# A change to a kernel

A Trainium2 kernel in raw Bass. Each change is traced through the code before it is run; then its result is given, and at the end why.

## The inputs

The reference program's inputs, by name, type and shape:

~~~text
x: float32 [6250, 128]
src: int32 [200000]
dst: int32 [200000]
edge_attr_64: float32 [200000, 64]
L0_gnn_W_e: float32 [64, 128]
L0_gnn_b_e: float32 [128]
L0_gnn_eps: float32 [1]
L0_gnn_W1: float32 [128, 256]
L0_gnn_b1: float32 [256]
L0_gnn_gamma: float32 [256]
L0_gnn_beta: float32 [256]
L0_gnn_W2: float32 [256, 128]
L0_gnn_b2: float32 [128]
L1_gnn_W0: float32 [128, 128]
L1_gnn_b0: float32 [128]
L1_gnn_W1: float32 [128, 128]
L1_gnn_b1: float32 [128]
L1_gnn_W2: float32 [128, 128]
L1_gnn_b2: float32 [128]
~~~

## The kernel

This version passes the check below. Parts that the changes do not touch are left out, as marked.

~~~python
from contextlib import ExitStack
import concourse.bass as bass
from concourse import mybir
F32 = mybir.dt.float32
F32R = mybir.dt.float32r
BF16 = mybir.dt.bfloat16
F16 = mybir.dt.float16
U8 = mybir.dt.uint8
U16 = mybir.dt.uint16
I32 = mybir.dt.int32
ALU = mybir.AluOpType
ACT = mybir.ActivationFunctionType
AX_X = mybir.AxisListType.X
P = 128
J = 8
GE = P * J
W = 72
R = 4
D = 20
DP = D // 4
HP = 4
HQ = HP // 2
ROWP = HP + 2
XB = 5
RB = 32
LB = 4
RE = 2
RING = 5
BEHIND = 2
TAKEN = 4
SLOTS = 3
FLAG_STEP = 20
PC = 7
CB = 25
BY_DVE = 4
WIDE = 2
TOP12 = -4096
MAGIC = 12582912.0
NIBBLES = 0x0F0F
ONE_BITS = 127 * 2.0 ** 23
FIELD_BITS = 4 * 2.0 ** 23
FREE_COL = 500
DIAG_AT = 16
DIAG = 184
IN_TABLE = "the tables hold offsets of these banks and blocks, made from node numbers below N"
def cdiv(a, b):
    return -(-a // b)
def build(nc, E, x_flat, x_rows, x_cols, src_slots, src_chunks, dst_rows, dst_slots, dst_chunks, edge_cols, we_rows, par_cols,
          w1_rows, w2_rows, wg_rows, b2_row, out):
    N, F = out.shape
    FE = edge_cols.shape[1]
    H = w1_rows.shape[1]
    NT = cdiv(N, P)
    NP = NT * P
    NL = N - (NT - 1) * P
    KW = cdiv(N, W)
    NA = max(NP, KW * W) + W
    G = cdiv(E, GE)
    GF = E // GE
    REST = E - GF * GE
    TP = REST // J
    G1 = G - P
    CH = G * J
    NCHK = cdiv(E, P)
    HC = NT * DP
    HB = NT * D
    NBLK = cdiv(N, D)
    LOOPS = NBLK * D
    NPR = cdiv(E, 2 * P)
    PIECES = NT // PC
    NCB = cdiv(NBLK, CB)
    LASTC = N - CB * D * (NCB - 1)
    NB = cdiv(N, 512)
    NB4 = cdiv(NT, 4)
    NB8 = cdiv(NT, 8)
    assert G == GF + 1 and REST % P == P // 2 and NBLK * D <= NP and 2 * HP == J and NT % PC == 0 and 2 * HC <= FREE_COL and F == P
    assert FE == P // 2 and H == 2 * P and 0 < G1 < P and CH - NCHK == XB and GF * J < NCHK <= CH and J == 8 and RB % J == 0
    hws = nc.dram_tensor("hws_scratch", (NP, F), F32)
    x1s = nc.dram_tensor("x1_spill", (NP, F), F32)
    tscr = nc.dram_tensor("table_scratch", (2 * P, 4 * HP), I32)
    adj = nc.dram_tensor("adjacency", (P, NBLK + 8, HB), U8)
    with ExitStack() as ctx:
        def sb(name, shape, dt=F32):
            return ctx.enter_context(nc.sbuf_tensor(name, shape, dt))
        def sem(name):
            return ctx.enter_context(nc.semaphore(name))
        def here():
            return cdiv(nc.sbuf_base, 32) * 32
        ones = sb("ones", [P, P])
        ones_b = sb("ones_b", [P, P], BF16)
        ident = sb("ident", [P, P])
        iota_w = sb("iota_w", [P, W])
        pid = sb("pid", [P, 1])
        one_eps = sb("one_eps", [P, 1])
        tiny = sb("tiny", [P, 1])
        diagonal = sb("diagonal", [P, DIAG], F16)
        we = sb("we", [FE + 1, F])
        w1 = sb("w1", [P, H])
        w2 = sb("w2", [P, 2, F])
        wg = sb("wg", [P, 3, F])
        par = sb("par", [P, 10])
        cols = par[:, 0:6]
        bg = par[:, 6:9]
        b2r = sb("b2r", [P, F])
        flag = sb("flag", [P, 4])
        sums = sb("sums", [1, 1])
        flag_i = sb("flag_i", [1, 2], I32)
        csum = sb("csum", [P, 2, NCB * PIECES])
        dinv_c = sb("dinv_c", [P, NT])
        stats = sb("stats", [P, NT, 6])
        stat2 = sb("stat2", [P, 2, NB, 6])
        mv = sb("mv", [P, NT, 2])
        rstd = sb("rstd", [P, NT])
        shift = sb("shift", [P, NT])
        bn = sb("bn", [P, 2, 4])
        gmm = sb("gmm", [P, 2, 3])
        blocks = sb("blocks", [P, 2, ROWP + HP])
        pairid = sb("pairid", [P, 2, ROWP])
        over = sb("over", [P, 2, ROWP])
        small = sb("small", [P, 3, 2, HP])
        fin = sb("fin", [P, 2, HP])
        back = sb("back", [P, 2, HP])
        second = sb("second", [P, 2, ROWP])
        odd = sb("odd", [P, 2, HP])
        bank = sb("bank", [P, 2, 3 * HP + HQ])
        round_of = sb("round_of", [P, 2, 3 * HP + HQ])
        basei = sb("basei", [1, G], I32)
        dead_at = here()
        iota_c = sb("iota_c", [P, 2 * HC], F16)
        idx = sb("idx", [P, G, J], I32)
        rel = sb("rel", [P, G, J])
        key = sb("key", [P, CH])
        scale = sb("scale", [P, CH])
        low2 = sb("low2", [P, CH], F16)
        work = sb("work", [P, 9574])
        xn_at = here()
        xn = sb("xn", [P, NT, F])
        dead_end = nc.sbuf_base
        acc_at = here()
        acc = sb("acc", [P, 2, NA])
        z_at = here()
        z = sb("z", [P, 2, NP])
        hT = z[:, 0, :]
        dinv_r = acc[:, 1, 0:NP]
        zf = z[:, :, :].rearrange("p a n -> p (a n)")
        gath = work[:, 0:R * J * F].rearrange("p (r j f) -> p r j f", r=R, j=J)
        eaT = work[:, 4096:4096 + RE * J * P].rearrange("p (r j e) -> p r j e", r=RE, j=J)
        onehot = sb("onehot", [P, 2, J, W])
        dst_r = zf[:, 0:4 * ROWP * P].rearrange("p (t c e) -> p t c e", t=2, c=ROWP).bitcast(I32)
        dst_c = zf[:, 3072:3072 + CH].bitcast(I32)
        src_c = zf[:, 4640:4640 + CH].bitcast(I32)
        dst_s = zf[:, 6208:6208 + CH].rearrange("p (g j) -> p g j", j=J).bitcast(I32)
        ten_f = zf[:, 0:CH]
        ten_c = zf[:, 0:CH].bitcast(I32)
        unit_c = zf[:, 7776:7776 + CH].bitcast(I32)
        spare_c = dst_c
        scale_i = scale[:, :].bitcast(I32)
        raw_hi = ten_c
        diag = zf[:, 9856:9856 + 2 * P].rearrange("p (t e) -> p t e", t=2)
        tabi = zf[:, 10112:10112 + 8 * HP].rearrange("p (t k) -> p t k", t=2).bitcast(I32)
        tab = zf[0:3, 10192:10192 + G * 3 * HP].bitcast(I32)
        hot = zf[:, 0:RB * HC].bitcast(BF16).rearrange("p (r n) -> p r n", r=RB)
        lows = zf[:, RB * HC:RB * HC + LB * J * P // 2].bitcast(BF16).rearrange("p (s q n) -> p s q n", s=LB, q=J)
        full_at = 4096 + RE * J * P
        full = work[:, full_at:full_at + SLOTS * 2 * HC].bitcast(U16).rearrange("p (s b h n) -> p s b h n", s=SLOTS, b=2, h=2)
        taken_at = full_at + SLOTS * 2 * HC
        taken = work[:, taken_at:taken_at + TAKEN * 2 * HC].bitcast(I32).rearrange("p (s n) -> p s n", s=TAKEN)
        taken_low = taken.bitcast(U16).rearrange("p s (b n two) -> p s b n two", b=2, two=2)[:, :, :, :, 0]
        assert taken_at + TAKEN * 2 * HC <= 9574 and RB * HC + LB * J * P // 2 <= 10112
        wide_at = dead_at
        rowt_at = cdiv(wide_at + WIDE * PC * CB * D * 4, 32) * 32
        halves_at = rowt_at + 2 * 2 * 2048
        halves = nc.alloc_sbuf_tensor_at("halves", [P, 2, NT, F], F32R, offset=halves_at)
        rowt = nc.alloc_sbuf_tensor_at("rowt", [P, 2, 512], F32, offset=rowt_at)
        cut = nc.alloc_sbuf_tensor_at("cut", [P, 2, 512], F32, offset=rowt_at + 4096)
        wide = nc.alloc_sbuf_tensor_at("wide", [P, WIDE, PC, CB * D], F32R, offset=wide_at)
        counts = [nc.alloc_sbuf_tensor_at(f"counts{i}", [P, CB, HB], U8, offset=at)
                  for i, at in enumerate((acc_at, z_at + NP * 4))]
        x1b = z[:, 1, :].rearrange("p (t f) -> p t f", t=NT)
        assert halves_at + 2 * NT * F * 4 <= dead_end and CB * HB <= NP * 4
        psE0 = ctx.enter_context(nc.psum_tensor("psE0", [P, J, P], F32))
        psA = ctx.enter_context(nc.psum_tensor("psA", [P, 5, 512], F32))
        psS = ctx.enter_context(nc.psum_tensor("psS", [P, 512], F32))
        psT0 = psA[:, 4, :]
        psE = [psE0, psA[:, 0:2, :].rearrange("p b (a e) -> p (b a) e", e=P)]
        psT = [psT0, psA[:, 2, :]]
        ring = psA[:, :, :].rearrange("p b n -> p (b n)")
        win = psS[:, 0:2 * W].rearrange("p (a w) -> p a w", a=2)
        x_in = sem("x_in")
        idx_in = sem("idx_in")
        cols_in = sem("cols_in")
        dst_in = sem("dst_in")
        slots_in = sem("slots_in")
        chunks_in = sem("chunks_in")
        we_in = sem("we_in")
        cols_par_in = sem("cols_par_in")
        base_ok = sem("base_ok")
        base_mm = sem("base_mm")
        par_in = sem("par_in")
        const_ok = sem("const_ok")
        passed = sem("passed")
        step = sem("step")
        ident_ok = sem("ident_ok")
        eps_ok = sem("eps_ok")
        bad_ok = sem("bad_ok")
        low_ok = sem("low_ok")
        rel_ok = sem("rel_ok")
        col_mm = sem("col_mm")
        agg0_ok = sem("agg0_ok")
        deg0_ok = sem("deg0_ok")
        tab_ok = sem("tab_ok")
        tab_out = sem("tab_out")
        tab_in = sem("tab_in")
        tab_read = sem("tab_read")
        ea_in = [sem(f"ea_in{i}") for i in range(RE)]
        rows_in = [sem(f"rows_in{i}") for i in range(R)]
        edge_mm = sem("edge_mm")
        sum_ok = sem("sum_ok")
        msg_ok = sem("msg_ok")
        hot_ok = sem("hot_ok")
        win_mm = sem("win_mm")
        win_added = sem("win_added")
        chunk_ok = sem("chunk_ok")
        chunk_mm = sem("chunk_mm")
        evac_ok = sem("evac_ok")
        apart_ok = sem("apart_ok")
        stored = [sem(f"stored{i}") for i in range(SLOTS)]
        mlp_mm = sem("mlp_mm")
        z_ok = sem("z_ok")
        bn_ok = sem("bn_ok")
        y_ok = sem("y_ok")
        o_mm = sem("o_mm")
        o_ok = sem("o_ok")
        x1_ok = sem("x1_ok")
        x1_out = sem("x1_out")
        x1_back = sem("x1_back")
        ln_stat = sem("ln_stat")
        ln_var = sem("ln_var")
        ln_dev = sem("ln_dev")
        ln_inv = sem("ln_inv")
        ln_ok = sem("ln_ok")
        bias_ok = sem("bias_ok")
        dev_c = sem("dev_c")
        dev_r = sem("dev_r")
        inv_r = sem("inv_r")
        var_ok = sem("var_ok")
        dev_ok = sem("dev_ok")
        col_ok = sem("col_ok")
        root_ok = sem("root_ok")
# ... lines 250 to 270 left out
        N_CONST = 8
        N_PAR = 4
        POOLE = [mybir.EngineType.Pool]
        SPE = [mybir.EngineType.SP]
        ACTE = [mybir.EngineType.Activation]
        PEE = [mybir.EngineType.PE]
        DVEE = [mybir.EngineType.DVE]
        STEP_E, STEP_O, STEP_C, STEP_V, STEP_S = range(5)
        def number(engines, ap, low, high):
            return nc.values_load(ap, engines=engines, min_val=low, max_val=high,
                                  skip_runtime_bounds_check_because=IN_TABLE)
        def numbers(engines, ap, low, high):
            return nc.values_load_multi_w_load_instructions(ap, engines=engines, min_val=low, max_val=high,
                                                            skip_runtime_bounds_check_because=IN_TABLE)[1]
        def apart(eng):
            eng.sem_inc(passed, 1)
        def either(eng, engines, k, general_path):
            eng.wait_ge(flag_ok, k + 1)
            general = number(engines, flag_i[0:1, k:k + 1], 0, 1)
            with eng.If(general):
                general_path(eng)
            with eng.Else():
                apart(eng)
        def size(g):
            return P if g < GF else TP
        def unit(lay, b, c):
            return (lay * NCB + b) * PIECES + c
        def alone(q):
            return WIDE <= q % (NCB * PIECES) < PIECES
        def shares_ve(q):
            return sum(not alone(k) for k in range(q + 1))
        def ready_after(c):
            return min((PC * c + PC - 1) // 4 + 1, NB4 - 1)
        def blocks_in(b):
            return min(CB, NBLK - CB * b)
        def widen(q, b, t0, t1):
            nb = blocks_in(b)
            to = wide[:, q % WIDE, t0:t1, 0:nb * D].rearrange("p a (k d) -> p a k d", d=D // 2)
            c = q % PIECES
            fro = of_sources(b_slot(q), 0, nb, PC * c + t0, PC * c + t1).rearrange("p k (a d) -> p a k d", d=D // 2)
            return to, fro
        def of_sources(slot, k0, k1, t0, t1):
            return counts[slot][:, k0:k1, :].rearrange("p k (h n) -> p (k h) n", h=2)[:, :, t0 * (D // 2):t1 * (D // 2)]
        def b_slot(q):
            return (q // PIECES) % 2
        def load_ea(sp, g):
            if g >= RE:
                sp.wait_ge(edge_mm, g - RE + 1)
            sp.dma_start(eaT[0:FE, g % RE, :, :], edge_cols[g, :, :, :]).then_inc(ea_in[g % RE], 16)
        sem_s = {n: sem("s_" + n) for n in ("idx", "dst", "rel", "zero", "cols", "agg0", "stage", "ea", "rows", "prod",
                                              "sum", "msg", "relk", "hot", "mm", "done")}
        sem_g = {n: sem("g_" + n) for n in ("idx", "dst", "rel", "turn0", "h0", "hw", "row", "table", "self", "acc0", "stage", "rows",
                                              "relk", "hot", "mm", "done", "scaled", "h")}
        g_relk = sb("g_relk", [P, J])
        g_stage = sb("g_stage", [P, J], I32)
        g_dst = key[:, :].rearrange("p (g j) -> p g j", j=J).bitcast(I32)
        g_rows = gath[:, 0, :, :]
        def general_index_loads(sp, sems, with_src):
            sp.dma_start(g_dst, dst_slots[:, :, :]).then_inc(sems["dst"], 16)
            if with_src:
                sp.dma_start(idx[:, :, :], src_slots[:, :, :]).then_inc(sems["idx"], 16)
        def general_groups(eng, body):
            with eng.Fori(0, GF) as g:
                body(g, P)
            body(GF, TP)
        def general_stage(act, sems, at, g, n):
            act.wait_ge(sems["done"], at * KW + g * KW + 1)
            act.activation(g_stage[0:n, :], idx[0:n, bass.ds(g, 1), :].rearrange("p a j -> p (a j)"), ACT.Copy
                           ).then_inc(sems["stage"], 1)
        def general_gather(gp, sems, table, at, g, n):
            gp.wait_ge(sems["stage"], at + g + 1)
            apart(gp)
            for j in range(J):
                gp.indirect_dma_start(g_rows[0:n, j, :], None, table, bass.IndirectOffsetOnAxis(ap=g_stage[0:n, j:j + 1], axis=0)
                                      ).then_inc(sems["rows"], 16)
        def general_window_mm(pe, sems, at, g, n, degrees):
            with pe.Fori(0, KW) as k:
                pe.wait_ge(sems["hot"], at * KW + g * KW + k + 1)
                pe.wait_ge(sems["done"], at * KW + g * KW + k + 1)
                for j in range(J):
                    mm = pe.matmul(psS[:, 0:W], g_rows[0:n, j, :], onehot[0:n, 0, j, :], start=(j == 0), stop=(j == J - 1))
                if degrees:
                    high = onehot[0:n, 0, :, :].bitcast(BF16).rearrange("p j (w h) -> p j w h", h=2)
                    for j in range(J):
                        mm = pe.matmul(psS[:, W:2 * W], ones_b[0:n, :], high[:, j, :, 1], start=(j == 0), stop=(j == J - 1))
                mm.then_inc(sems["mm"], 1)
# ... lines 357 to 371 left out
        def general_sum_sp(sp):
            general_index_loads(sp, sem_s, False)
            sp.wait_ge(win_added, G)
            sp.dma_start(acc[:, 0, 0:NP], x_cols[:, :]).then_inc(sem_s["cols"], 16)
            def body(g, n):
                sp.wait_ge(sem_s["done"], g * KW + 1)
                part = edge_cols[bass.ds(g, 1), :, :, :].rearrange("a k j p -> k (a j p)")
                sp.dma_start(eaT[0:FE, 0, :, :].rearrange("k j p -> k (j p)"), part).then_inc(sem_s["ea"], 16)
            general_groups(sp, body)
        def general_sum_pool(gp):
            general_groups(gp, lambda g, n: general_gather(gp, sem_s, x_flat[:, :], 0, g, n))
        def general_sum_act(act):
            def body(g, n):
                general_stage(act, sem_s, 0, g, n)
                act.wait_ge(sem_s["sum"], g + 1)
                act.activation(g_rows[0:n, :, :], g_rows[0:n, :, :], ACT.Relu).then_inc(sem_s["msg"], 1)
            general_groups(act, body)
        def general_sum_pe(pe):
            def body(g, n):
                pe.wait_ge(sem_s["ea"], 16 * g + 16)
                for j in range(J):
                    mm = pe.matmul(psE0[0:n, j, :], eaT[0:FE + 1, 0, j, 0:n], we[:, :], start=True, stop=True)
                mm.then_inc(sem_s["prod"], 1)
                pe.wait_ge(sem_s["msg"], g + 1)
                apart(pe)
                general_window_mm(pe, sem_s, 0, g, n, True)
            general_groups(pe, body)
            pe.wait_ge(sem_s["done"], G * KW + 1)
# ... lines 400 to 411 left out
            def body(g, n):
                ve.wait_ge(sem_s["rows"], 16 * J * g + 16 * J)
                ve.wait_ge(sem_s["prod"], g + 1)
                ve.tensor_tensor(g_rows[0:n, :, :], psE0[0:n, :, :], g_rows[0:n, :, :], ALU.add).then_inc(sem_s["sum"], 1)
                ve.wait_ge(sem_s["done"], g * KW + 1)
                general_window_add(ve, sem_s, 0, g, n, True)
            general_groups(ve, body)
            ve.wait_ge(sem_s["done"], G * KW + 1)
        def general_layers_sp(sp):
            general_index_loads(sp, sem_g, True)
            for lay in range(3):
                for b in range(NB4):
                    n = min(4, NT - 4 * b)
                    sp.wait_ge(sem_g["row"], lay * NB4 + (b + 1))
                    sp.dma_start(hws[4 * b * P:(4 * b + n) * P, :].rearrange("(t p) f -> p t f", p=P),
                                 xn[:, 4 * b:4 * b + n, :]).then_inc(sem_g["table"], 16)
            sp.wait_ge(sem_g["table"], 48 * NB4)
        def general_layers_pool(gp):
            for lay in range(3):
                gp.wait_ge(sem_g["table"], (lay + 1) * (16 * NB4))
                general_groups(gp, lambda g, n: general_gather(gp, sem_g, hws[:, :], lay * G, g, n))
        def general_layers_act(act):
            act.wait_ge(sem_g["idx"], 16)
            for lay in range(3):
                act.wait_ge(sem_g["acc0"], lay * NB + NB)
                general_groups(act, lambda g, n: general_stage(act, sem_g, lay * G, g, n))
                for b in range(NB):
                    n = min(512, NP - 512 * b)
                    act.wait_ge(sem_g["scaled"], lay * NB + (b + 1))
                    act.activation(hT[:, 512 * b:512 * b + n], acc[:, 0, 512 * b:512 * b + n], ACT.Relu,
                                   bias=bg[:, lay:lay + 1]).then_inc(sem_g["h"], 1)
                act.wait_ge(sem_g["h"], lay * NB + NB)
# ... lines 444 to 471 left out
                def body(g, n):
                    pe.wait_ge(sem_g["rows"], 16 * J * (lay * G) + 16 * J * g + 16 * J)
                    apart(pe)
                    general_window_mm(pe, sem_g, lay * G, g, n, False)
                general_groups(pe, body)
            pe.wait_ge(sem_g["h"], 3 * NB)
        def general_layers_ve(ve):
# ... lines 479 to 489 left out
            for lay in range(3):
                for b in range(NB4):
                    n = min(4, NT - 4 * b)
                    ve.wait_ge(sem_g["hw"], lay * NB4 + (b + 1))
                    if lay > 0 and b == 0:
                        ve.wait_ge(sem_g["table"], lay * 16 * NB4)
                    ve.tensor_tensor(xn[:, 4 * b:4 * b + n, :], psT[b % 2][:, 0:P * n].rearrange("p (a e) -> p a e", a=n),
# ... lines 497 to 514 left out
        def _(sp):
            sp.dma_start(idx[:, :, :], src_slots[:, :, :]).then_inc(idx_in, 16)
            for g in range(RE):
                load_ea(sp, g)
            sp.wait_ge(tab_ok, 1)
# ... lines 520 to 523 left out
            for i in range(2):
                sp.dma_start(tab[1 + i:2 + i, 0:G * HQ].rearrange("r (g i) -> r g i", i=HQ),
                             tscr[0:G, 3 * HP + i * HQ:3 * HP + (1 + i) * HQ].rearrange("g (r i) -> r g i", r=1)).then_inc(tab_in, 16)
            sp.wait_ge(tab_in, 48)
            def store(w, at):
                sp.wait_ge(apart_ok, w + 1)
                if w >= 1:
                    sp.wait_ge(stored[(w - 1) % SLOTS], 16 * ((w - 1) // SLOTS + 1))
                sp.dma_start(adj[:, bass.ds(at, 2), :].rearrange("p a n -> p (a n)"),
                             full[:, w % SLOTS, :, :, :].rearrange("p b h n -> p (b h n)").bitcast(U8)).then_inc(stored[w % SLOTS], 16)
            for s in range(G + 1):
                if s + RE < G:
                    load_ea(sp, s + RE)
                if s >= 1:
                    at = numbers(SPE, tab[2:3, HQ * (s - 1):HQ * s], 0, NBLK + 6)
                    if s == G:
                        sp.sem_inc(tab_read, 1)
                    for i in range(HQ):
                        store(HQ * (s - 1) + i, at[i])
            either(sp, SPE, 0, general_sum_sp)
            for i in range(SLOTS):
                sp.wait_ge(stored[i], 16 * ((HQ * G + SLOTS - 1 - i) // SLOTS))
            for lay in range(3):
                for b in range(NCB):
                    q = unit(lay, b, 0)
                    if lay == 0 and b == 0:
                        sp.wait_ge(mlp_mm, NB)
                    elif lay == 0 and b == 1:
                        for r in range(NB4):
                            n = min(4, NT - 4 * r)
# ... lines 554 to 560 left out
                    nb = blocks_in(b)
                    sp.dma_start(counts[b_slot(q)][:, 0:nb, :], adj[:, CB * b + 2:CB * b + 2 + nb, :]).then_inc(a_in[b_slot(q)], 16)
            sp.wait_ge(wide_ve, shares_ve(unit(2, NCB - 2, PIECES - 1)))
            sp.wait_ge(wide_act, unit(2, NCB - 1, 0))
            sp.dma_start(x1b[:, :, :], x1s[:, :].rearrange("(t p) f -> p t f", p=P)).then_inc(x1_back, 16)
            either(sp, SPE, 1, general_layers_sp)
            for b in range(NB4):
                n = min(4, NT - 4 * b)
                sp.wait_ge(f_ok, min(4 * (b + 1), NT))
                if b < NB4 - 1:
                    sp.dma_start(out[4 * b * P:4 * (b + 1) * P, :].rearrange("(t p) f -> p t f", p=P),
                                 x1b[:, 4 * b:4 * b + n, :]).then_inc(out_in, 16)
                else:
                    sp.dma_start(out[(NT - 1) * P:N, :], x1b[0:NL, NT - 1, :]).then_inc(out_in, 16)
            sp.wait_ge(out_in, 16 * NB4)
        @block.gpsimd
        def _(gp):
            gp.iota(iota_c[:, :], [[1, 2 * HC]], base=0, channel_multiplier=0,
                    allow_small_or_imprecise_dtypes=True).then_inc(const_ok, 1)
            gp.iota(pid[:, :], [[1, 1]], base=0, channel_multiplier=1,
                    allow_small_or_imprecise_dtypes=True).then_inc(const_ok, 1)
            gp.iota(iota_w[:, :], [[1, W]], base=0, channel_multiplier=0,
                    allow_small_or_imprecise_dtypes=True).then_inc(const_ok, 1)
            gp.iota(pairid[:, :, :], [[HP * P, 2], [1, ROWP]], base=-1, channel_multiplier=HP,
                    allow_small_or_imprecise_dtypes=True).then_inc(const_ok, 1)
            gp.memset(ones[:, :], 1.0).then_inc(const_ok, 1)
            gp.memset(ones_b[:, :], 1.0).then_inc(const_ok, 1)
            gp.memset(tiny[:, :], 1e-5).then_inc(const_ok, 1)
            gp.memset(csum[:, :, :], 0.0).then_inc(const_ok, 1)
            gp.memset(acc[:, 1, :], 0.0).then_inc(deg0_ok, 1)
            gp.memset(acc[:, 0, NP:NA], 0.0).then_inc(deg0_ok, 1)
            gp.wait_ge(idx_in, 16)
            gp.wait_ge(tab_ok, 1)
            for g in range(G):
                if g >= R:
                    gp.wait_ge(win_mm, g - R + 1)
                for j in range(J):
                    gp.indirect_dma_start(gath[0:size(g), g % R, j, :], None, x_flat[:, :],
                                          bass.IndirectOffsetOnAxis(ap=idx[0:size(g), g, j:j + 1], axis=0)
                                          ).then_inc(rows_in[g % R], 16)
            either(gp, POOLE, 0, general_sum_pool)
            either(gp, POOLE, 1, general_layers_pool)
        @block.scalar
        def _(act):
            act.dma_start(dst_r[:, :, :, :].rearrange("p t c e -> p t (c e)"), dst_rows[:, :, :]).then_inc(dst_in, 16)
            act.dma_start(we[:, :], we_rows[:, :]).then_inc(we_in, 16)
            act.dma_start(par[:, :], par_cols[:, :]).then_inc(cols_par_in, 16)
            act.dma_start(dst_c, dst_chunks[:, :]).then_inc(chunks_in, 16)
            act.dma_start(src_c, src_chunks[:, :]).then_inc(chunks_in, 16)
            act.dma_start(dst_s, dst_slots[:, :, :]).then_inc(slots_in, 16)
            act.dma_start(acc[:, 0, 0:NP], x_cols[:, :]).then_inc(cols_in, 16)
            act.dma_start(w1[:, :], w1_rows[:, :]).then_inc(par_in, 16)
            act.dma_start(w2[:, :, :], w2_rows[:, :, :]).then_inc(par_in, 16)
            act.dma_start(wg[:, :, :], wg_rows[:, :, :]).then_inc(par_in, 16)
            act.dma_start(b2r[:, :], b2_row.partition_broadcast(P)).then_inc(par_in, 16)
            act.dma_start(xn[:, :, :], x_rows[:, :, :]).then_inc(x_in, 16)
            def rectify(g):
                n = size(g)
                act.wait_ge(sum_ok, g + 1)
                act.activation(gath[0:n, g % R, :, :], gath[0:n, g % R, :, :], ACT.Relu).then_inc(msg_ok, 1)
            act.wait_ge(cols_par_in, 16)
            act.activation(one_eps[:, :], par[:, 9:10], ACT.Copy, bias=1.0).then_inc(eps_ok, 1)
            act.wait_ge(eps_ok, 1)
            act.wait_ge(cols_in, 16)
            act.activation(acc[:, 0, 0:NP], acc[:, 0, 0:NP], ACT.Copy, scale=one_eps[:, 0:1]).then_inc(agg0_ok, 1)
            rectify(0)
            def evacuate(w, at):
                act.wait_ge(chunk_mm, w + 1)
                if w >= TAKEN:
                    act.wait_ge(apart_ok, w - TAKEN + 1)
                act.activation(taken[:, w % TAKEN, :], ring[:, bass.ds(at, 2 * HC)], ACT.Copy).then_inc(evac_ok, 1)
            act.wait_ge(tab_in, 48)
            for s in range(G):
                at = numbers(ACTE, tab[1:2, HQ * s:HQ * s + HQ], 0, (RING - 1) * 512)
                if s + 1 < G:
                    rectify(s + 1)
                for i in range(HQ):
                    evacuate(HQ * s + i, at[i])
            either(act, ACTE, 0, general_sum_act)
            act.wait_ge(tab_read, 1)
            for b in range(NB):
                n = min(512, N - 512 * b)
                act.wait_ge(mlp_mm, b + 1)
                for h in range(2):
                    act.activation(z[:, h, 512 * b:512 * b + n], psE[b % 2][:, 4 * h:4 * h + 4, :].rearrange(
                        "p a e -> p (a e)")[:, 0:n], ACT.Identity, bias=cols[:, h:h + 1]).then_inc(z_ok, 1)
            act.wait_ge(bn_ok, 2)
            for h in range(2):
                act.activation(bn[:, h, 2:3], bn[:, h, 1:2], ACT.Sqrt, bias=tiny[:, 0:1]).then_inc(root_ok, 1)
            act.wait_ge(col_mm, 1)
            act.activation(dinv_c[:, :], psS[:, 0:NT], ACT.Sqrt, bias=1.0).then_inc(dev_c, 1)
            def rectified_bn(b):
                n = min(512, N - 512 * b)
                for h in range(2):
                    act.activation(z[:, h, 512 * b:512 * b + n], z[:, h, 512 * b:512 * b + n], ACT.Relu,
                                   bias=bn[:, h, 3:4], scale=bn[:, h, 2:3]).then_inc(y_ok, 1)
            def deviation(b):
                n = min(4, NT - 4 * b)
                act.wait_ge(ln_var, b + 1)
                act.activation(rstd[:, 4 * b:4 * b + n], mv[:, 4 * b:4 * b + n, 1], ACT.Sqrt, bias=tiny[:, 0:1]).then_inc(ln_dev, 1)
            def normalised(b):
                n = min(4, NT - 4 * b)
                act.wait_ge(ln_inv, b + 1)
                for t in range(4 * b, 4 * b + n):
                    ins = act.activation(xn[:, t, :], xn[:, t, :], ACT.Identity, bias=shift[:, t:t + 1], scale=rstd[:, t:t + 1])
                ins.then_inc(x1_ok, 1)
            act.wait_ge(bn_ok, 3)
            for b in range(NB4 + 2):
                if b < NB:
                    rectified_bn(b)
                if 1 <= b <= NB4:
                    deviation(b - 1)
                if b >= 2:
                    normalised(b - 2)
            def root_of_degrees(b):
                n = CB * D if b < NCB - 1 else LASTC
                part = dinv_r[:, CB * D * b:CB * D * b + n]
                act.activation(part, part, ACT.Sqrt, bias=1.0).then_inc(dev_r, 1)
            def widen_act(q, b):
                act.wait_ge(looped, q // PIECES + 1)
                if q >= WIDE:
                    if alone(q):
                        act.wait_ge(wide_used, q - WIDE + 1)
                    act.wait_ge(wide_used2, q - WIDE + 1)
                to, fro = widen(q, b, 0 if alone(q) else BY_DVE, PC)
                if q < NCB * PIECES:
                    act.activation(to, fro, ACT.Copy, accum_out=csum[:, 1, q:q + 1]).then_inc(wide_act, 1)
                else:
                    act.activation(to, fro, ACT.Copy).then_inc(wide_act, 1)
            def high_half(lay, b):
                n = min(4, NT - 4 * b)
                act.wait_ge(d_cut, lay * NB4 + b + 1)
                if b == 0 and lay == 0:
                    act.wait_ge(x1_out, 16 * NB4)
                elif b == 0:
                    act.wait_ge(wide_used2, lay * NCB * PIECES)
                act.activation(halves[:, 0, 4 * b:4 * b + n, :], cut[:, b % 2, 0:P * n].rearrange("p (a e) -> p a e", a=n),
                               ACT.Copy).then_inc(d_high, 1)
            def relu_out(lay, b):
                n = CB * D if b < NCB - 1 else LASTC
                act.wait_ge(d_out, lay * NCB + (b + 1))
                act.activation(hT[:, CB * D * b:CB * D * b + n], rowt[:, b % 2, 0:n], ACT.Relu, bias=bg[:, lay:lay + 1]
                               ).then_inc(d_h, 1)
            for lay in range(3):
                if lay == 0:
                    for c in range(WIDE):
                        widen_act(unit(0, 0, c), 0)
                for g in range(NB4):
                    high_half(lay, g)
                    for c in range(PIECES - WIDE):
                        if ready_after(c) == g:
                            widen_act(unit(lay, 0, c + WIDE), 0)
                if lay == 0:
                    root_of_degrees(0)
                for b in range(1, NCB):
                    for c in range(PIECES):
                        widen_act(unit(lay, b, c), b)
                        if lay == 0 and c == min(3, PIECES - 1):
                            root_of_degrees(b)
                        if c == min(2, PIECES - 1):
                            relu_out(lay, b - 1)
                if lay < 2:
                    for c in range(WIDE):
                        widen_act(unit(lay + 1, 0, c), 0)
                relu_out(lay, NCB - 1)
            act.wait_ge(d_h, 3 * NCB)
            either(act, ACTE, 1, general_layers_act)
            act.wait_ge(var_ok, 1)
            act.activation(rstd[:, :], mv[:, :, 1], ACT.Sqrt, bias=tiny[:, 0:1]).then_inc(dev_ok, 1)
        @block.tensor
        def _(pe):
            def edge_product(g, j0, j1):
                n = size(g)
                if j0 == 0:
                    pe.wait_ge(ea_in[g % RE], 16 * (g // RE + 1))
                    if g >= 1:
                        pe.wait_ge(sum_ok, g)
                for j in range(j0, j1):
                    mm = pe.matmul(psE0[0:n, j, :], eaT[0:FE + 1, g % RE, j, 0:n], we[:, :], start=True, stop=True)
                if j1 == J:
                    mm.then_inc(edge_mm, 1)
            def window(s):
                n = size(s)
                pe.wait_ge(msg_ok, s + 1)
                pe.wait_ge(hot_ok, s + 1)
                if s >= 1:
                    pe.wait_ge(win_added, s)
                if s == FLAG_STEP:
                    pe.wait_ge(bad_ok, 1)
                    pe.transpose(psS[0:1, 2 * P:3 * P], flag[:, 1:2], ident[:, :]).then_inc(over_mm, 1)
                for j in range(J):
                    pe.matmul(psS[:, 0:W], gath[0:n, s % R, j, :], onehot[0:n, s % 2, j, :], start=(j == 0), stop=(j == J - 1))
                high = onehot[0:n, s % 2, :, :].bitcast(BF16).rearrange("p j (w h) -> p j w h", h=2)
                for j in range(J):
                    mm = pe.matmul(psS[:, W:2 * W], ones_b[0:n, :], high[:, j, :, 1], start=(j == 0), stop=(j == J - 1))
                mm.then_inc(win_mm, 1)
            def chunk_pair(p, even_at, odd_at, clear_at):
                pe.wait_ge(chunk_ok, 2 * p + 2)
                w = p // 2
                if p % 2 == 0 and w > BEHIND:
                    pe.wait_ge(evac_ok, w - BEHIND)
                pe.matmul(ring[:, FREE_COL:][:, bass.ds(clear_at, 1)], lows[:, (p // HP) % LB, 2 * p % J, :], ones_b[:, 0:1], start=True, stop=True)
                for k in (2 * p, 2 * p + 1):
                    for half, at in enumerate((even_at, odd_at)):
                        mm = pe.matmul(ring[:, HC * half:][:, bass.ds(at, HC)], lows[:, (k // J) % LB, k % J, :], hot[:, k % RB, HC * half:HC * half + HC],
                                       start=(k < 1 and half < 1), stop=True, skip_group_check=(k >= 1 or half >= 1))
                if p % 2 == 1:
                    mm.then_inc(chunk_mm, 1)
            pe.wait_ge(base_ok, 2)
            for t in range(2):
                mm = pe.matmul(psS[:, P * t:P * t + P], ones[:, :], diag[:, t, :], start=True, stop=True)
            mm.then_inc(base_mm, 1)
            pe.wait_ge(we_in, 16)
            edge_product(0, 0, J)
            edge_product(1, 0, J)
            pe.wait_ge(rel_ok, 2)
            pe.wait_ge(tab_in, 48)
            for s in range(G):
                row = 3 * HP * s
                at = numbers(PEE, tab[0:1, row:row + 3 * HP], 0, (RING - 1) * 512)
                window(s)
                for i in range(HP):
                    chunk_pair(HP * s + i, at[i], at[HP + i], at[2 * HP + i])
                if s + 2 < G:
                    edge_product(s + 2, 0, J)
            pe.wait_ge(win_added, G)
            pe.wait_ge(evac_ok, HQ * G)
            pe.wait_ge(par_in, 16 * N_PAR)
            either(pe, PEE, 0, general_sum_pe)
            for b in range(NB):
                n = min(512, N - 512 * b)
                if b >= 2:
                    pe.wait_ge(z_ok, 2 * (b - 1))
                for h in range(2):
                    mm = pe.matmul(psE[b % 2][:, 4 * h:4 * h + 4, :].rearrange("p a e -> p (a e)")[:, 0:n],
                                   w1[:, P * h:P * h + P], acc[:, 0, 512 * b:512 * b + n], start=True, stop=True)
                mm.then_inc(mlp_mm, 1)
            for t in range(NT):
                mm = pe.matmul(psS[:, t:t + 1], dinv_r[0:1, P * t:P * t + P], ones[0:1, 0:1], start=True, stop=True)
            mm.then_inc(col_mm, 1)
            def second_product(b):
                n = min(4, NT - 4 * b)
                pe.wait_ge(y_ok, min(2 * (b + 1), 2 * NB))
                if b >= 2:
                    pe.wait_ge(o_ok, b - 1)
                for t in range(4 * b, 4 * b + n):
                    m = min(P, N - P * t)
                    for h in range(2):
                        mm = pe.matmul(psT[b % 2][0:m, P * (t % 4):P * (t % 4) + P], z[:, h, P * t:P * t + m],
                                       w2[:, h, :], start=(h == 0), stop=(h == 1))
                mm.then_inc(o_mm, 1)
            def turned_rows(b):
                n = min(4, NT - 4 * b)
                pe.wait_ge(x1_ok, b + 1)
                if b >= 2:
                    pe.wait_ge(t_ok, b - 1)
                for t in range(n):
                    mm = pe.transpose(psE[b % 2][:, t, :], xn[:, 4 * b + t, :], ident[:, :])
                mm.then_inc(t_mm, 1)
            for b in range(NB4 + 3):
                if b < NB4:
                    second_product(b)
                if b >= 3:
                    turned_rows(b - 3)
            pe.wait_ge(t_ok, NB4)
            pe.wait_ge(col_ok, 1)
            def rows_times_weights(lay, b):
                n = min(4, NT - 4 * b)
                if lay > 0:
                    pe.wait_ge(d_h, (lay - 1) * NCB + min((512 * b + P * n - 1) // (CB * D), NCB - 1) + 1)
                if b >= 2:
                    pe.wait_ge(d_taken, lay * NB4 + (b - 1))
                for t in range(n):
                    mm = pe.matmul(psT[b % 2][:, P * t:P * t + P], hT[:, P * (4 * b + t):P * (4 * b + t) + P],
                                   wg[:, lay, :], start=True, stop=True)
                mm.then_inc(d_hw, 1)
            for lay in range(3):
                for b in range(3):
                    rows_times_weights(lay, b)
                for b in range(NCB):
                    n = CB * D if b < NCB - 1 else LASTC
                    if b >= 2:
                        pe.wait_ge(d_out, lay * NCB + (b - 1))
                    dest = psE[b % 2][:, 0:4, :].rearrange("p a e -> p (a e)")
                    for c in range(PIECES):
                        q = unit(lay, b, c)
                        for a in range(PC):
                            t = PC * c + a
                            if alone(q):
                                if a == 0:
                                    pe.wait_ge(wide_act, q + 1)
                            elif a == 0:
                                pe.wait_ge(wide_ve, shares_ve(q))
                            elif a == BY_DVE:
                                pe.wait_ge(wide_act, q + 1)
                            if b == 0 and t % 4 == 0:
                                if t // 4 + 3 < NB4:
                                    rows_times_weights(lay, t // 4 + 3)
                                pe.wait_ge(d_split, lay * NB4 + (t // 4 + 1))
                                pe.wait_ge(d_high, lay * NB4 + (t // 4 + 1))
                            for half in range(2):
                                mm = pe.matmul(dest[:, 0:n], halves[:, half, t, :], wide[:, q % WIDE, a, 0:n],
                                               start=(t == 0 and half == 0), stop=True,
                                               skip_group_check=not (t == 0 and half == 0))
                            if a == BY_DVE - 1:
                                mm.then_inc(wide_used, 1)
# ... lines 867 to 882 left out
        def _(ve):
            steps = [0]
            def link(ins):
                ins.then_inc(step, 1)
                steps[0] += 1
                ve.wait_ge(step, steps[0])
# ... lines 889 to 892 left out
            link(ve.memset(psA[:, RING - 1, :], 0.0))
            link(ve.memset(eaT[FE:FE + 1, :, :, :], 1.0))
            first, top = blocks[:, :, 0:ROWP], blocks[:, :, ROWP:ROWP + HP]
            here_, prev, nxt = first[:, :, 1:HP + 1], first[:, :, 0:HP], first[:, :, 2:HP + 2]
# ... lines 897 to 916 left out
            upper = second[:, :, 1:HP + 1]
            next_four = second[:, :, :].rearrange("p t (q two) -> p t q two", two=2)[:, :, 1:HQ + 1, 1]
            link(ve.scalar_tensor_tensor(odd[:, :, :], upper, -2.0, here_, ALU.mult, ALU.add))
            link(ve.tensor_tensor(bank[:, :, 0:HP], upper, odd[:, :, :], ALU.add))
            link(ve.tensor_copy(bank[:, :, HP:2 * HP], upper))
            link(ve.scalar_tensor_tensor(bank[:, :, 2 * HP:3 * HP], upper, 1.0, odd[:, :, :], ALU.add, ALU.add))
            link(ve.tensor_scalar(bank[:, :, 3 * HP:3 * HP + HQ], next_four, RING - 1.0, None, ALU.add))
            link(ve.tensor_scalar(round_of[:, :, :], bank[:, :, :], 1.0 / RING, 0.5 / RING - 0.5, ALU.mult, ALU.add))
            link(ve.tensor_scalar(round_of[:, :, :], round_of[:, :, :], MAGIC, None, ALU.add))
            link(ve.tensor_scalar(round_of[:, :, :], round_of[:, :, :], -MAGIC, None, ALU.add))
            link(ve.scalar_tensor_tensor(bank[:, :, :], round_of[:, :, :], -float(RING), bank[:, :, :], ALU.mult, ALU.add))
            link(ve.tensor_scalar(bank[:, :, :], bank[:, :, :], 512.0, None, ALU.mult))
            link(ve.tensor_copy(tabi[:, :, 0:3 * HP + HQ], bank[:, :, :]))
            ve.tensor_scalar(tabi[:, :, 3 * HP + HQ:4 * HP], next_four, 2.0, None, ALU.mult).then_inc(tab_ok, 1)
            ve.wait_ge(chunks_in, 32)
            link(ve.tensor_scalar(ten_f, dst_c, 2.0 / D, 1.0 / D - 0.5, ALU.mult, ALU.add))
# ... lines 933 to 940 left out
            link(ve.tensor_scalar(spare_c, ten_c, 1, 1, ALU.logical_shift_right, ALU.bitwise_and))
            link(ve.scalar_tensor_tensor(key[:, :], spare_c, float(HC), unit_c, ALU.mult, ALU.add))
            link(ve.tensor_scalar(raw_hi, src_c, 7, 0xFFFF, ALU.logical_shift_right, ALU.bitwise_and))
            link(ve.scalar_tensor_tensor(key[:, :], raw_hi, float(DP), key[:, :], ALU.mult, ALU.add))
# ... lines 945 to 969 left out
            def raise_flag():
                ve.wait_ge(over_mm, 1)
                ve.wait_ge(win_mm, FLAG_STEP + 1)
                link(ve.tensor_reduce(flag[0:1, 3:4], psS[0:1, 2 * P:3 * P], AX_X, ALU.max))
                link(ve.tensor_scalar(flag_i[0:1, 0:1], flag[0:1, 3:4], 0.0, None, ALU.is_gt))
            def add_rows(g):
                n = size(g)
                ve.wait_ge(rows_in[g % R], 16 * J * (g // R + 1))
                ve.wait_ge(edge_mm, g + 1)
                ve.tensor_tensor(gath[0:n, g % R, :, :], psE0[0:n, :, :], gath[0:n, g % R, :, :], ALU.add).then_inc(sum_ok, 1)
            def window_hot(g):
                n = size(g)
                if g >= 2:
                    ve.wait_ge(win_mm, g - 1)
                ve.tensor_tensor(onehot[0:n, g % 2, :, :], rel[0:n, g, :].unsqueeze(2).to_broadcast([n, J, W]),
                                 iota_w[0:n, :].unsqueeze(1).to_broadcast([n, J, W]), ALU.is_equal).then_inc(hot_ok, 1)
            def low_hots(s):
                if s >= LB:
                    ve.wait_ge(chunk_mm, HQ * (s - LB + 1))
                ve.tensor_tensor(lows[:, s % LB, :, :], low2[:, J * s:J * s + J].unsqueeze(2).to_broadcast([P, J, P]),
                                 iota_c[:, 0:P].unsqueeze(1).to_broadcast([P, J, P]), ALU.is_equal).then_inc(low_ok, 1)
            def chunk_hot(k):
                if k >= RB:
                    ve.wait_ge(chunk_mm, (k - RB) // 4 + 1)
                if k % J == 0:
                    ve.wait_ge(low_ok, k // J + 1)
                ve.tensor_scalar(hot[:, k % RB, :], iota_c[:, :], key[:, k:k + 1], scale[:, k:k + 1], ALU.is_equal, ALU.mult).then_inc(chunk_ok, 1)
            def take_apart(w):
                ve.wait_ge(evac_ok, w + 1)
                if w >= SLOTS:
                    ve.wait_ge(stored[w % SLOTS], 16 * (w // SLOTS))
                to, fro = full[:, w % SLOTS, :, :, :], taken_low[:, w % TAKEN, :, :]
                ve.tensor_scalar(to[:, :, 0, :], fro, NIBBLES, None, ALU.bitwise_and)
                ve.tensor_scalar(to[:, :, 1, :], fro, 4, NIBBLES, ALU.logical_shift_right, ALU.bitwise_and).then_inc(apart_ok, 1)
            def add_window(g, at):
                ve.wait_ge(win_mm, g + 1)
                ve.tensor_tensor(acc[:, :, bass.ds(at, W)], win, acc[:, :, bass.ds(at, W)], ALU.add).then_inc(win_added, 1)
            def base_of(g):
                return number(DVEE, basei[0:1, g:g + 1], 0, N - 1)
# ... lines 1009 to 1097 left out
            def inverse(b):
                n = min(4, NT - 4 * b)
                ve.wait_ge(ln_dev, b + 1)
                ve.reciprocal(rstd[:, 4 * b:4 * b + n], rstd[:, 4 * b:4 * b + n]).then_inc(ln_ok, 1)
                ve.wait_ge(ln_ok, b + 1)
                ve.scalar_tensor_tensor(shift[:, 4 * b:4 * b + n], mv[:, 4 * b:4 * b + n, 0], -1.0, rstd[:, 4 * b:4 * b + n],
                                        ALU.mult, ALU.mult).then_inc(ln_inv, 1)
            def take_turned(b):
                n = min(4, NT - 4 * b)
                ve.wait_ge(t_mm, b + 1)
                ve.tensor_copy(hT[:, 512 * b:512 * b + P * n], psE[b % 2][:, 0:n, :].rearrange("p a e -> p (a e)")
                               ).then_inc(t_ok, 1)
# ... lines 1110 to 1118 left out
            def inverse_root(b):
                n = CB * D if b < NCB - 1 else LASTC
                part = dinv_r[:, CB * D * b:CB * D * b + n]
                ve.wait_ge(dev_r, b + 1)
                ve.reciprocal(part, part).then_inc(inv_r, 1)
            def widen_ve(q, b):
                ve.wait_ge(looped, q // PIECES + 1)
                if q >= WIDE:
                    ve.wait_ge(wide_used, q - WIDE + 1)
                to, fro = widen(q, b, 0, BY_DVE)
                if q < NCB * PIECES:
                    ve.tensor_scalar(to, fro, 1.0, None, ALU.mult, ALU.add, accum_out=csum[:, 0, q:q + 1]).then_inc(wide_ve, 1)
                else:
                    ve.tensor_copy(to, fro).then_inc(wide_ve, 1)
            def add_self_loops(load):
                b = load % NCB
                ve.wait_ge(a_in[load % 2], 16 * (load // 2 + 1))
                lo = CB * D * b
                hi = lo + blocks_in(b) * D
                for t in range(lo // P, cdiv(hi, P)):
                    k0, k1 = max(lo, P * t) // D, cdiv(min(hi, P * t + P), D)
                    part = of_sources(load % 2, k0 - CB * b, k1 - CB * b, t, t + 1)
                    at = DIAG_AT + D * k0 - P * t
                    ins = ve.tensor_tensor(part, diagonal[:, at:at + D * (k1 - k0)].rearrange("p (k d) -> p k d", d=D // 2), part, ALU.add)
                ins.then_inc(looped, 1)
            def low_half(lay, b):
                n = min(4, NT - 4 * b)
                row = rowt[:, b % 2, 0:P * n]
                ve.wait_ge(d_hw, lay * NB4 + (b + 1))
                if lay > 0 and b == 0:
                    ve.wait_ge(d_h, lay * NCB)
                if lay == 0 and b == 0:
                    ve.wait_ge(x1_out, 16 * NB4)
                ve.tensor_tensor(row.rearrange("p (a e) -> p a e", a=n), psT[b % 2][:, 0:P * n].rearrange("p (a e) -> p a e", a=n),
# ... lines 1153 to 1155 left out
                if b >= 2:
                    ve.wait_ge(d_high, lay * NB4 + (b - 1))
                ve.tensor_scalar(cut[:, b % 2, 0:P * n].bitcast(I32), row.bitcast(I32), TOP12, None, ALU.bitwise_and
                                 ).then_inc(d_cut, 1)
                ve.wait_ge(d_cut, lay * NB4 + (b + 1))
                if lay > 0 and b == 0:
                    ve.wait_ge(wide_used2, lay * NCB * PIECES)
                ve.tensor_tensor(halves[:, 1, 4 * b:4 * b + n, :], row.rearrange("p (a e) -> p a e", a=n),
                                 cut[:, b % 2, 0:P * n].rearrange("p (a e) -> p a e", a=n), ALU.subtract
                                 ).then_inc(d_split, 1)
            def scale_out(lay, b):
                n = CB * D if b < NCB - 1 else LASTC
                if lay == 0:
                    ve.wait_ge(inv_r, b + 1)
                ve.wait_ge(wide_used2, unit(lay, b, PIECES))
                if b >= 2:
                    ve.wait_ge(d_h, lay * NCB + (b - 1))
                ve.tensor_tensor(rowt[:, b % 2, 0:n], psE[b % 2][:, 0:4, :].rearrange("p a e -> p (a e)")[:, 0:n],
                                 dinv_r[:, CB * D * b:CB * D * b + n], ALU.mult).then_inc(d_out, 1)
            for lay in range(3):
# ... lines 1176 to 1185 left out
                for b in range(1, NCB):
                    for c in range(PIECES):
                        widen_ve(unit(lay, b, c), b)
                        if lay == 0 and c == min(4, PIECES - 1):
                            inverse_root(b)
                        if c == 1:
                            scale_out(lay, b - 1)
                        if c == min(5, PIECES - 1) and lay * NCB + b + 1 < 3 * NCB:
                            add_self_loops(lay * NCB + b + 1)
                if lay < 2:
# ... lines 1196 to 1217 left out
def kernel(**inputs):
# ... lines 1219 to 1228 left out
    src, dst = (np.concatenate([a, np.tile(a[-64:], cdiv(more, 64))[:more]]) for a in (src, dst))
    attr = np.concatenate([attr, np.zeros((more, attr.shape[1]), attr.dtype)])
    x = np.concatenate([x, np.zeros((tiles * P - n, f), x.dtype)])
    ends = np.concatenate([np.tile(dst[:1], 2 * P), dst, np.tile(dst[-64:], ((2 * P - groups) * GE + 2 * P) // 64)])
# ... lines 1233 to 1235 left out
    laid = dict(x_flat=x, x_rows=x.reshape(tiles, P, f).transpose(1, 0, 2), x_cols=x.T,
# ... lines 1237 to 1241 left out
                par_cols=np.concatenate([weight[k].reshape(-1, P).T for k in ("L0_gnn_b1", "L0_gnn_gamma", "L0_gnn_beta",
                                                                              "L1_gnn_b0", "L1_gnn_b1", "L1_gnn_b2")]
                                        + [np.tile(weight["L0_gnn_eps"], (P, 1))], axis=1),
# ... lines 1245 to 1247 left out
    for name, value in laid.items():
        arrays[f"in_{name}"] = np.ascontiguousarray(value)
        args[name] = nc.dram_tensor(f"in_{name}", arrays[f"in_{name}"].shape,
                                    mybir.dt.from_np(arrays[f"in_{name}"].dtype), kind="ExternalInput").ap()
    out = nc.dram_tensor("out_0", (n, f), F32, kind="ExternalOutput").ap()
# ... lines 1253 to 1256 left out
~~~

## The check

Each version is built for the chip and then run in the instruction-level simulator with its race detector on. The run must end, and the outputs must be finite and agree with the reference within bounds. A version can fail by a data race, a semaphore race, a deadlock, NaN or inf, wrong values, a read of memory that it has not written, or a refusal by the build. The simulator fills memory that was never written with NaN and refuses most reads of bytes that still belong to an earlier tile.

## Change 1, to the kernel above

~~~diff
--- before.py
+++ after.py
@@ -15,14 +15,14 @@
 J = 8
 GE = P * J
 W = 72
-R = 4
+R = 5
 D = 20
 DP = D // 4
 HP = 4
 HQ = HP // 2
 ROWP = HP + 2
 XB = 5
-RB = 32
+RB = 24
 LB = 4
 RE = 2
 RING = 5
@@ -132,7 +132,7 @@
         key = sb("key", [P, CH])
         scale = sb("scale", [P, CH])
         low2 = sb("low2", [P, CH], F16)
-        work = sb("work", [P, 9574])
+        work = sb("work", [P, 8638])
         xn_at = here()
         xn = sb("xn", [P, NT, F])
         dead_end = nc.sbuf_base
@@ -144,7 +144,7 @@
         dinv_r = acc[:, 1, 0:NP]
         zf = z[:, :, :].rearrange("p a n -> p (a n)")
         gath = work[:, 0:R * J * F].rearrange("p (r j f) -> p r j f", r=R, j=J)
-        eaT = work[:, 4096:4096 + RE * J * P].rearrange("p (r j e) -> p r j e", r=RE, j=J)
+        eaT = work[:, R * J * F:R * J * F + RE * J * P].rearrange("p (r j e) -> p r j e", r=RE, j=J)
         onehot = sb("onehot", [P, 2, J, W])
         dst_r = zf[:, 0:4 * ROWP * P].rearrange("p (t c e) -> p t c e", t=2, c=ROWP).bitcast(I32)
         dst_c = zf[:, 3072:3072 + CH].bitcast(I32)
@@ -161,12 +161,12 @@
         tab = zf[0:3, 10192:10192 + G * 3 * HP].bitcast(I32)
         hot = zf[:, 0:RB * HC].bitcast(BF16).rearrange("p (r n) -> p r n", r=RB)
         lows = zf[:, RB * HC:RB * HC + LB * J * P // 2].bitcast(BF16).rearrange("p (s q n) -> p s q n", s=LB, q=J)
-        full_at = 4096 + RE * J * P
+        full_at = R * J * F + RE * J * P
         full = work[:, full_at:full_at + SLOTS * 2 * HC].bitcast(U16).rearrange("p (s b h n) -> p s b h n", s=SLOTS, b=2, h=2)
-        taken_at = full_at + SLOTS * 2 * HC
-        taken = work[:, taken_at:taken_at + TAKEN * 2 * HC].bitcast(I32).rearrange("p (s n) -> p s n", s=TAKEN)
+        taken_at = RB * HC + LB * J * P // 2
+        taken = zf[:, taken_at:taken_at + TAKEN * 2 * HC].bitcast(I32).rearrange("p (s n) -> p s n", s=TAKEN)
         taken_low = taken.bitcast(U16).rearrange("p s (b n two) -> p s b n two", b=2, two=2)[:, :, :, :, 0]
-        assert taken_at + TAKEN * 2 * HC <= 9574 and RB * HC + LB * J * P // 2 <= 10112
+        assert full_at + SLOTS * 2 * HC <= 8638 and taken_at + TAKEN * 2 * HC <= 10112
         wide_at = dead_at
         rowt_at = cdiv(wide_at + WIDE * PC * CB * D * 4, 32) * 32
         halves_at = rowt_at + 2 * 2 * 2048
@@ -638,6 +638,7 @@
                     evacuate(HQ * s + i, at[i])
             either(act, ACTE, 0, general_sum_act)
             act.wait_ge(tab_read, 1)
+            act.wait_ge(apart_ok, HQ * G)
             for b in range(NB):
                 n = min(512, N - 512 * b)
                 act.wait_ge(mlp_mm, b + 1)
@@ -779,10 +780,10 @@
                 row = 3 * HP * s
                 at = numbers(PEE, tab[0:1, row:row + 3 * HP], 0, (RING - 1) * 512)
                 window(s)
+                if s + 2 < G:
+                    edge_product(s + 2, 0, J)
                 for i in range(HP):
                     chunk_pair(HP * s + i, at[i], at[HP + i], at[2 * HP + i])
-                if s + 2 < G:
-                    edge_product(s + 2, 0, J)
             pe.wait_ge(win_added, G)
             pe.wait_ge(evac_ok, HQ * G)
             pe.wait_ge(par_in, 16 * N_PAR)
~~~

### Trace

**1. The hunks.**
- `R` goes 4→5: `gath` slots, the `rows_in` list, the `win_mm` wait of the gather.
- `RB` goes 32→24: slots of `hot` and the `chunk_mm` wait.
- `work` goes 9574→8638 words, which moves `xn` and `dead_end`.
- `eaT` starts at `R * J * F`, and `full_at` follows it.
- `taken` moves from `work` into `zf`, with a new assert.
- ACT gains `act.wait_ge(apart_ok, HQ * G)` before it writes `z`.
- PE issues `edge_product(s + 2)` before the chunk pairs of step s.

**2. Sizes.** The old assert `taken_at + TAKEN * 2 * HC <= 9574` reads 6144 + 14·HC. With NT = 49, HC = 245, it is exactly 9574. Other, smaller NT values that satisfy `NT % PC == 0` leave slack; 49 fits the exact total. So NP = 6272 and `zf` has 12544 words. Gaps of 1568 between the index views fit CH = 1568, G = 196.

**3. Layout of `work`.** `gath` is 0..5120, `eaT` 5120..7168, `full` 7168..8638 (3·490 = 1470). The end equals the declared size, and no two overlap. The ones row is set through `eaT[FE:FE + 1, :, :, :]`, so it follows the view. The loads and general path also use the names.

**4. Layout of `zf`.** `hot` is 0..5880, `lows` 5880..7928, `taken` 7928..9888, below 10112. `tabi` at 10112 and `tab` at 10192 are untouched. However, `diag` is 9856..10112, so slot 3 of `taken` (9398..9888) lies over 32 of its columns. Can ACT write it while PE still reads? `evacuate(3)` waits `chunk_mm` 4, raised by a matmul after the two `diag` matmuls, and the Trainium skill says that matmuls start and complete in program order. The read is over.

**5. Other early views under `taken`.** `unit_c` is 7776..9344. DVE reads it to form `key` under `link`, and `chunk_hot` uses `key` before the `chunk_mm` that ACT waits on. That chain orders ACT's write. The old `lows` held 7840..9888, so any live use there during the loop would already have met it.

**6. `lows` now over `src_c` (4640..6208) and `dst_s` (6208..7776).** Could `low_hots(0)` destroy `dst_s` before `rel` is formed from it? Both are DVE work, but the order of setup and prologue is in omitted lines. Formerly these words were hit only from `hot` slot 18 onward. The printed setup helpers precede the loop helpers, and PE needs `rel_ok` 2 before its first window. No printed line contradicts the order; it stays an unseen point.

**7. `taken` handshake.** w = 0..3 fill slots 0..3. w = 4 waits `apart_ok` 1, so `take_apart(0)` has read slot 0. w = 391 waits 388, covering w = 387, the previous user of slot 3. DVE waits `evac_ok` w + 1 before reading. The handshake does not depend on which buffer holds the slots.

**8. End of the loop.** ACT writes `z[:, 1, ...]` over words 6272 upward, which includes `taken`. Formerly DVE's reads of `taken` were elsewhere. The new wait asks for 2·196 = 392. SP's last `store(391, ...)` waits `apart_ok` 392 as well, so 392 increments are needed already and the value is reachable. It stands before the first `z` write, and `mlp_mm` covers PE's reads of `hot` and `lows`. Could the wait close a cycle? Only if DVE's last `take_apart` came after a wait on `z_ok`; the last `evac_ok` is given before this wait, so its inputs are ready. DVE's tail is omitted.

**9. Gather with R = 5.** g = 5 waits `win_mm` 1 and reuses slot 0 after window 0. g = 195 waits 191, so window 190, slot 0's previous user, is done. `rows_in[0]` for g = 5 must reach 256; each group gives 8·16 = 128. Group 5's DMAs start after window 0, which followed `msg_ok` 1 and thus group 0's full count. No increments of two groups mix. `gath[0:n, s % R, ...]` is used by all of DVE, ACT and PE. The last group's 40 partitions are read as 40.

**10. `hot` with RB = 24.** k = 24 waits `chunk_mm` 1, raised after chunks 0..3. k = 28 waits 2. k = 1567 waits 1543 // 4 + 1 = 386, covering chunk 1543. 24 % 8 = 0 holds the assert. PE reads `hot[:, k % RB]` with the same name.

**11. The moved `edge_product`.** It waits `sum_ok` s + 2, that is `add_rows(s+1)`, before the pairs of step s. `add_rows(s+1)` needs `edge_mm` s + 2, issued in step s − 1 or the prologue, and the gathered rows of s + 1, whose gather needs only `win_mm` s − 3. Does DVE wait for chunk pairs of step s first? ACT runs `rectify(s + 1)` before `evacuate(2s)`, so `take_apart(2s)` already requires `sum_ok` s + 2. `add_window(s)` needs `window(s)`, still ahead on PE. The final `chunk_hot` of step m needs `chunk_mm` 2m − 4, the pairs of step m − 3. A cycle needs m = s + 3 built before `add_rows(s+1)`. The DVE loop is omitted, and such a distance is not suggested by the printed lines. For s = 0 the wait is `sum_ok` 2; for s = 194 and 195 no product is issued.

**12. `psE0`.** Product s + 2 overwrites both banks after `add_rows(s+1)` read them, as `pe.wait_ge(sum_ok, g)` demands. It touches neither `ring` nor `psS`.

**13. The dead region.** From `dead_at`: `iota_c` 980→992, four arrays of 6272 = 25088, `low2` 3136, giving 29216; `work` 34552→34560 gives 63776; `xn` 25088 gives 88864. Against it: `wide` 28000, `rowt` and `cut` 8192, so `halves` starts at 36192 and ends at 36192 + 50176 = 86368. The assert holds with about 2.5 KB left, whether or not padding is counted.

**14. `halves` over more of `xn` and `full`.** `xn` now starts at 63776, so the overlap grows. `high_half` waits `x1_out` 16·NB4 at layer 0 and `low_half` prints the same wait, after the spill DMAs. `full` is behind SP's `stored` waits. `rowt` and `cut` end at 36192, clear of `xn`.

**15. Weighing.** No printed line yields a fault. The riskiest new access is ACT's `z` write over `taken`, closed by `act.wait_ge(apart_ok, HQ * G)`. Remaining doubt is the omitted DVE order: the run-ahead of `chunk_hot`, and `low_hots(0)` against the read of `dst_s`. The forecast is a pass.

Verdict before the run: it passes the check (chance of passing: 82 in 100).

### Result

The version passed the check. It also gave the right result on a Trainium2 chip.

## Why change 1 passed

A near version failed with a data race:

~~~text
RaceCondition: Single-core race (core 0)
WRITE(z) without proper synchronization with prior op READ(z) that updates stored0 to 2096, but this WRITE only waited on stored0 >= 2080. The prior op is SDMA packets on HWDGE queue of SP (qSPDynamicHW) engines 0,1,2,3,4,5,6,7,8,9,10,11,12,13,14,15 (#591 on engine 0).
Prior Instruction I-3390 :  SP DMACopy out=[dt.uint8@adjacency_set:R[SP_tmp_3388][[314580, 128], [1, 1960]], R64[SP_bcreg1_lo:SP_bcreg1_hi]] in=[dt.uint8@z_set+31712:[[50176, 128], [1, 1960]], R64[SP_bcreg1_lo:SP_bcreg1_hi]] queue=qSPDynamicHW mode=Copy oob_is_err=True cce_op=AluOpType.bypass single_packet=False ant_dge_precooked=True  update:S[stored0]+=16
[cut]
~~~

From that version to this one:

~~~diff
--- before.py
+++ after.py
@@ -133,5 +133,5 @@
         scale = sb("scale", [P, CH])
         low2 = sb("low2", [P, CH], F16)
-        work = sb("work", [P, 9128])
+        work = sb("work", [P, 8638])
         xn_at = here()
         xn = sb("xn", [P, NT, F])
@@ -162,10 +162,10 @@
         hot = zf[:, 0:RB * HC].bitcast(BF16).rearrange("p (r n) -> p r n", r=RB)
         lows = zf[:, RB * HC:RB * HC + LB * J * P // 2].bitcast(BF16).rearrange("p (s q n) -> p s q n", s=LB, q=J)
-        full_at = RB * HC + LB * J * P // 2
-        full = zf[:, full_at:full_at + SLOTS * 2 * HC].bitcast(U16).rearrange("p (s b h n) -> p s b h n", s=SLOTS, b=2, h=2)
-        taken_at = R * J * F + RE * J * P
-        taken = work[:, taken_at:taken_at + TAKEN * 2 * HC].bitcast(I32).rearrange("p (s n) -> p s n", s=TAKEN)
+        full_at = R * J * F + RE * J * P
+        full = work[:, full_at:full_at + SLOTS * 2 * HC].bitcast(U16).rearrange("p (s b h n) -> p s b h n", s=SLOTS, b=2, h=2)
+        taken_at = RB * HC + LB * J * P // 2
+        taken = zf[:, taken_at:taken_at + TAKEN * 2 * HC].bitcast(I32).rearrange("p (s n) -> p s n", s=TAKEN)
         taken_low = taken.bitcast(U16).rearrange("p s (b n two) -> p s b n two", b=2, two=2)[:, :, :, :, 0]
-        assert taken_at + TAKEN * 2 * HC <= 9128 and full_at + SLOTS * 2 * HC <= 10112
+        assert full_at + SLOTS * 2 * HC <= 8638 and taken_at + TAKEN * 2 * HC <= 10112
         wide_at = dead_at
         rowt_at = cdiv(wide_at + WIDE * PC * CB * D * 4, 32) * 32
@@ -639,4 +639,5 @@
             either(act, ACTE, 0, general_sum_act)
             act.wait_ge(tab_read, 1)
+            act.wait_ge(apart_ok, HQ * G)
             for b in range(NB):
                 n = min(512, N - 512 * b)
~~~

The easiest place to break is the tail of the loop, where ACT refills `z` with `act.activation(z[:, h, ...` over words that the chunk buffers use.

In the near version `full` lay in `zf` from word 24·245 + 2048 = 7928, byte 31712. That is the message's `z_set+31712`. Each `store` DMA reads it. Slot 0 takes w = 0, 3, ..., 390, so `stored0` ends at 131·16 = 2096. SP raises `tab_read` before `store(390)`. By then `store(388)` has waited for 2080, which is the value that the message says the writer had seen. The last read of slot 0 was therefore unordered with a write of `z`, likely ACT's; the message does not print the writer.

Here `full` is back in `work`. SP waits for 2096, 2096 and 2080 on the three `stored` semaphores before it loads `counts`.

`taken` is now in `z`, words 7928 to 9888, and its last reader is DVE's `take_apart(391)`. `evac_ok` 392 shows that `taken` was written, not that it was read. `act.wait_ge(apart_ok, HQ * G)`, 392, covers the read. The version without that wait is not run.

The deciding rule comes from the code and the message: an overwrite by another engine must wait for the last reader's completion.

The trace in hindsight. The forecast was right. Step 8 decided it: it names the `z` write over `taken`, the 392 increments of `apart_ok`, and why the wait can be met. The message confirms three sizes used in steps 2 to 4: 50176 bytes of `z` per partition, 1960 bytes per slot, and offset 31712 = 4·7928. Its 2096 = 16·131 fits G = 196.

Steps 5, 6 and 11 rested partly on omitted DVE lines, and step 8 left DVE's tail open. The pass shows no harmful order in the run built: neither `low_hots(0)` over `dst_s`, nor a cycle through `chunk_hot` and the moved `edge_product`. Step 8 did not say that `tab_read` and `evac_ok` leave the final reads uncovered.

To carry over. When a slot buffer is moved into memory that a later phase overwrites, find who reads its last slots and check that the overwriter waits for that reader's final completion count. A count raised when the slots are filled, or before the last reads are issued, does not cover that read.
